# A change to a kernel

A Trainium2 kernel in raw Bass. Each change is traced through the code before it is run; then its result is given, and at the end why.

## The inputs

From the reference program:

~~~python
kernel_name = 'mk_cond_resid_d4_seqx_r4_459fa4'
~~~

The reference program's inputs, by name, type and shape:

~~~text
x: float32 [8, 256, 256]
itok_B_0_63: int32 [8]
itok_B_0_2: int32 [8]
itok_B_0_7: int32 [8]
itok_B_0_6: int32 [8]
L0_cond_W: float32 [64, 256, 256]
L0_cond_b: float32 [64, 256]
L1_cond_W1: float32 [256, 64]
L1_cond_b1: float32 [64]
L1_cond_v: float32 [64]
L2_cond_weight: float32 [8, 256, 256]
L2_cond_bias: float32 [8, 256]
L3_cond_down_w: float32 [8, 256, 128]
L3_cond_down_b: float32 [8, 128]
L3_cond_up_w: float32 [8, 128, 256]
L3_cond_up_b: float32 [8, 256]
L3_cond_ln_g: float32 [8, 256]
L3_cond_ln_b: float32 [8, 256]
~~~

## The kernel

This version passes the check below.

~~~python
from contextlib import ExitStack
import concourse.bass as bass
from concourse import mybir
F32 = mybir.dt.float32
I32 = mybir.dt.int32
ALU = mybir.AluOpType
ACT = mybir.ActivationFunctionType
AX = mybir.AxisListType
P = 128
BATCHES, SEQ, DIM = 8, 256, 256
CH = DIM // P
TB = SEQ // P
ATT = 64
BOT = 128
NTYPES = 3
ROW = CH * DIM
W0_COLS = ROW + CH
W2_COLS = ROW + CH
W3_COLS = CH * BOT + DIM + 1
BU, G, B_ROW = range(3)
ROWS_COLS = 3 * DIM
MASK_COLS = P + 2 * TB
MASKED = 1e30
HUGE = 3e38
EPS = 1e-5
WARMUP = 4
STAGES = 4
STEPS = BATCHES + STAGES - 1
LOOP_FROM, LOOP_TO = 3, 7
def build(nc, xT, w0, w1, b1, v, w2, w3, rows, ids, out):
    with ExitStack() as ctx:
        def sb(name, shape, dt=F32):
            return ctx.enter_context(nc.sbuf_tensor(name, shape, dt))
        def pair(name, shape, dt=F32):
            return [sb(f"{name}{i}", shape, dt) for i in range(2)]
        def bank(name):
            return ctx.enter_context(nc.psum_tensor(name, [P, 512], F32))
        def sem(name):
            return ctx.enter_context(nc.semaphore(name))
        ident = sb("ident", [P, P])
        ones = sb("ones", [P, P])
        masks = sb("masks", [P, NTYPES, MASK_COLS])
        half_neg = sb("half_neg", [P, TB])
        w1_sb = sb("w1_sb", [P, CH, ATT])
        b1_sb = sb("b1_sb", [P, ATT])
        v_sb = sb("v_sb", [P, ATT])
        ids_sb = sb("ids_sb", [1, 4 * BATCHES], I32)
        x0_fm = pair("x0_fm", [P, CH, SEQ])
        w0_sb = pair("w0_sb", [P, W0_COLS])
        w2_sb = pair("w2_sb", [P, W2_COLS])
        w3_sb = pair("w3_sb", [P, W3_COLS])
        rows_sb = pair("rows_sb", [P, ROWS_COLS])
        x1_fm = pair("x1_fm", [P, CH, SEQ])
        x1_tm = pair("x1_tm", [P, TB, DIM])
        pre = pair("pre", [P, TB, ATT])
        att = pair("att", [P, TB, ATT])
        attv = pair("attv", [P, TB, ATT])
        nscore = pair("nscore", [P, TB])
        mask_b = pair("mask_b", [P, MASK_COLS])
        rcount = pair("rcount", [P, TB])
        nbmax = pair("nbmax", [P, TB])
        nbmax_o = pair("nbmax_o", [P, TB])
        dkey = pair("dkey", [P, TB])
        nmasked = pair("nmasked", [P, TB, P])
        nmax = pair("nmax", [P, TB])
        dother = pair("dother", [P, TB])
        prob = pair("prob", [P, TB, P])
        psum_row = pair("psum_row", [P, TB])
        wother = pair("wother", [P, TB])
        rowsum = pair("rowsum", [P, TB])
        rsum = pair("rsum", [P, TB])
        rdenom = pair("rdenom", [P, TB])
        wother_n = pair("wother_n", [P, TB])
        prob_n = pair("prob_n", [P, TB, P])
        prob_t = pair("prob_t", [P, TB, P + 4])
        wother_all = pair("wother_all", [P, SEQ])
        x2_fm = pair("x2_fm", [P, CH, SEQ])
        x3_fm = pair("x3_fm", [P, CH, SEQ])
        z_fm = pair("z_fm", [P, SEQ])
        x3_tm = pair("x3_tm", [P, TB, DIM])
        x3bu = pair("x3bu", [P, TB, DIM])
        x3b = pair("x3b", [P, TB, DIM])
        y_tm = pair("y_tm", [P, TB, DIM])
        stats = pair("stats", [P, TB, 6])
        meanvar = pair("meanvar", [P, TB, 2])
        veps = pair("veps", [P, TB])
        rstd = pair("rstd", [P, TB])
        nmean = pair("nmean", [P, TB])
        n_tm = pair("n_tm", [P, TB, DIM])
        scaled = pair("scaled", [P, TB, DIM])
        out_tm = pair("out_tm", [P, TB, DIM])
        centred = sb("centred", [P, TB, DIM])
        ps_l0 = bank("ps_l0")
        ps_x1 = bank("ps_x1")
        ps_xp = bank("ps_xp")
        ps_du = bank("ps_du")
        ps_pl = bank("ps_pl")
        ps_x3 = bank("ps_x3")
        ps_s = bank("ps_s")
        ps_t = bank("ps_t")
        scores = ps_s[:, 0:SEQ]
        key_sums = ps_s[:, SEQ:SEQ + TB]
        down = ps_du[:, SEQ:2 * SEQ]
        ps_up = [ps_du[:, 0:SEQ], ps_x3[:, 0:SEQ]]
        ps_l2 = [ps_pl[:, 0:SEQ], ps_x1[:, 0:SEQ]]
        ps_l0_halves = [ps_l0[:, 0:SEQ], ps_l0[:, SEQ:2 * SEQ]]
        ps_l0_first = [ps_l0[:, 0:SEQ], ps_du[:, 0:SEQ]]
        ps_l0_second = [ps_pl[:, 0:SEQ], ps_xp[:, 0:SEQ]]
        ps_pool = [x[:, :].rearrange("p (b n) -> p b n", b=TB) for x in (ps_pl, ps_t)]
        ids_in = sem("ids_in")
        consts_in = sem("consts_in")
        x0_in = [sem(f"x0_in{i}") for i in range(2)]
        w0_in = [sem(f"w0_in{i}") for i in range(2)]
        w2_in = [sem(f"w2_in{i}") for i in range(2)]
        rows_in = [sem(f"rows_in{i}") for i in range(2)]
        w3_in = [sem(f"w3_in{i}") for i in range(2)]
        stored = [sem(f"stored{i}") for i in range(2)]
        gp_own = sem("gp_own")
        ident_ready = sem("ident_ready")
        l0_done = sem("l0_done")
        down_done = sem("down_done")
        probt_done = sem("probt_done")
        up_done = sem("up_done")
        pool_done = sem("pool_done")
        ksum_done = sem("ksum_done")
        x1t_done = sem("x1t_done")
        att_done = sem("att_done")
        l2_done = sem("l2_done")
        x3t_done = sem("x3t_done")
        score_done = sem("score_done")
        nbmax_ready = sem("nbmax_ready")
        nbmax_o_ready = sem("nbmax_o_ready")
        dkey_ready = sem("dkey_ready")
        nmask_ready = sem("nmask_ready")
        dother_ready = sem("dother_ready")
        rowsum_ready = sem("rowsum_ready")
        probn_ready = sem("probn_ready")
        wothern_ready = sem("wothern_ready")
        x1fm_ready = sem("x1fm_ready")
        rcount_ready = sem("rcount_ready")
        rsum_ready = sem("rsum_ready")
        veps_ready = sem("veps_ready")
        rdenom_ready = sem("rdenom_ready")
        x2fm_ready = sem("x2fm_ready")
        pre_ready = sem("pre_ready")
        nscore_ready = sem("nscore_ready")
        y_ready = sem("y_ready")
        last_x3bu_ready = sem("last_x3bu_ready")
        stats_ready = sem("stats_ready")
        meanvar_ready = sem("meanvar_ready")
        nmean_ready = sem("nmean_ready")
        x3fm_ready = sem("x3fm_ready")
        x3b_ready = sem("x3b_ready")
        centred_ready = sem("centred_ready")
        last_out_ready = sem("last_out_ready")
        ekey_ready = sem("ekey_ready")
        wother_ready = sem("wother_ready")
        prob_ready = sem("prob_ready")
        z_ready = sem("z_ready")
        x3tm_ready = sem("x3tm_ready")
        probt_ready = sem("probt_ready")
        wall_ready = sem("wall_ready")
        x1tm_ready = sem("x1tm_ready")
        tanh_ready = sem("tanh_ready")
        ntm_ready = sem("ntm_ready")
        mask_ready = sem("mask_ready")
        rstd_ready = sem("rstd_ready")
        x3bu_ready = sem("x3bu_ready")
        scaled_ready = sem("scaled_ready")
        out_ready = sem("out_ready")
        def run(eng, step):
            step(0, LOOP_FROM - 1)
            with eng.Fori(0, (LOOP_TO - LOOP_FROM) // 2) as q:
                step(q, LOOP_FROM)
                step(q, LOOP_FROM + 1)
            step(0, LOOP_TO)
        def batch(q, r):
            if isinstance(q, int) and not 0 <= 2 * q + r < BATCHES:
                return None
            return 2 * q + r, r % 2, q + r // 2
        def upto(b, per_batch=1):
            return b * per_batch + per_batch
        def row_of(p, r):
            return rows_sb[p][:, r * DIM:(r + 1) * DIM].rearrange("p (o d) -> p o d", o=1).to_broadcast([P, TB, DIM])
        def in_step(q, r):
            return [batch(q, r - s) for s in range(STAGES)] + [batch(q, r + 1)]
        HEAD = [batch(0, b) for b in range(3)]
        TAIL = [batch(0, b) for b in range(BATCHES - 3, BATCHES)]
        block = ctx.enter_context(nc.Block())
        @block.sync
        def _(sp):
            def row(table, b, field, n):
                return sp.value_load(table[0:1, bass.ds(b + field * BATCHES, 1)], min_val=0, max_val=n - 1)
            def load_w0(X, early=False):
                b, p, n = X
                i = row(ids if early else ids_sb, b, 0, w0.shape[0])
                if not early:
                    sp.wait_ge(l0_done, upto(b - 2, CH))
                    sp.wait_ge(x1fm_ready, upto(b - 2, CH))
                sp.dma_start(w0_sb[p][:, :], w0[bass.ds(i, 1), :, :].rearrange("o p n -> (o p) n")).then_inc(w0_in[p], 16)
            def load_w2(X, early=False):
                b, p, n = X
                i = row(ids if early else ids_sb, b, 2, w2.shape[0])
                if not early:
                    sp.wait_ge(l2_done, upto(b - 2, CH))
                    sp.wait_ge(x3fm_ready, upto(b - 2, CH))
                sp.dma_start(w2_sb[p][:, :], w2[bass.ds(i, 1), :, :].rearrange("o p n -> (o p) n")).then_inc(w2_in[p], 16)
            def load_w3(X, early=False):
                b, p, n = X
                i = row(ids if early else ids_sb, b, 3, w3.shape[0])
                if not early:
                    sp.wait_ge(y_ready, upto(b - 2, TB))
                sp.dma_start(w3_sb[p][:, :], w3[bass.ds(i, 1), :, :].rearrange("o p n -> (o p) n")).then_inc(w3_in[p], 16)
            def load_rows(X, early=False):
                b, p, n = X
                i = row(ids if early else ids_sb, b, 3, w3.shape[0])
                if not early:
                    sp.wait_ge(scaled_ready, upto(b - 2))
                sp.dma_start(rows_sb[p][:, :], rows[bass.ds(i, 1), :].to_broadcast([P, ROWS_COLS])).then_inc(rows_in[p], 16)
            def store(X):
                b, p, n = X
                sp.wait_ge(out_ready, upto(b))
                sp.dma_start(out[bass.ds(b, 1), :, :, :].rearrange("o p s d -> (o p) s d"), out_tm[p][:, :, :]).then_inc(stored[p], 16)
            b0, b1_, b2 = HEAD
            load_w0(b0, early=True)
            load_w0(b1_, early=True)
            load_w2(b0, early=True)
            sp.wait_ge(ids_in, 16)
            load_w0(b2)
            load_w2(b1_, early=True)
            load_w3(b0, early=True)
            load_rows(b0, early=True)
            def step(q, r):
                A, B, C, D, N = in_step(q, r)
                if N:
                    load_w0(N)
                load_w2(A)
                load_w3(B, early=isinstance(q, int) and B[0] < 2)
                load_rows(B, early=isinstance(q, int) and B[0] < 2)
                if D:
                    store(D)
            run(sp, step)
            t5, t6, t7 = TAIL
            load_w3(t7)
            load_rows(t7)
            store(t5)
            store(t6)
            b, p, n = t7
            for s in range(TB):
                sp.wait_ge(last_out_ready, s + 1)
                sp.dma_start(out[b, :, s, :], out_tm[p][:, s, :]).then_inc(stored[p], 16)
            sp.wait_ge(stored[1 - p], 16 * (BATCHES // 2))
            sp.wait_ge(stored[p], 16 * (BATCHES // 2 - 1 + TB))
        @block.tensor
        def _(pe):
            def l0_half(X, m, banks=ps_l0_halves):
                b, p, n = X
                if m == 0:
                    pe.wait_ge(x0_in[p], (n + 1) * 16)
                    pe.wait_ge(w0_in[p], (n + 1) * 16)
                elif banks is ps_l0_halves:
                    pe.wait_ge(x1fm_ready, CH * b + 1)
                for k in range(CH):
                    mm = nc.tensor.matmul(banks[m], w0_sb[p][:, k * DIM + m * P:k * DIM + (m + 1) * P],
                                          x0_fm[p][:, k, :], start=(k == 0), stop=(k == CH - 1))
                mm.then_inc(l0_done, 1)
            def x1_to_tm(X):
                b, p, n = X
                pe.wait_ge(x1fm_ready, upto(b, CH))
                for k in range(CH):
                    for s in range(TB):
                        mm = nc.tensor.transpose(ps_x1[:, s * DIM + k * P:s * DIM + (k + 1) * P],
                                                 x1_fm[p][:, k, s * P:(s + 1) * P], ident[:, :])
                mm.then_inc(x1t_done, 1)
            def score_layer(X):
                b, p, n = X
                pe.wait_ge(x1fm_ready, upto(b, CH))
                for s in range(TB):
                    for k in range(CH):
                        mm = nc.tensor.matmul(ps_t[:, s * ATT:(s + 1) * ATT], x1_fm[p][:, k, s * P:(s + 1) * P],
                                              w1_sb[:, k, :], start=(k == 0), stop=(k == CH - 1))
                mm.then_inc(att_done, 1)
            def score_rows(X):
                b, p, n = X
                pe.wait_ge(nscore_ready, upto(b, TB))
                for l in range(TB):
                    mm = nc.tensor.transpose(scores[:, l * P:(l + 1) * P], nscore[p][:, l:l + 1].to_broadcast([P, P]), ident[:, :])
                mm.then_inc(score_done, 1)
            def key_sum_rows(X):
                b, p, n = X
                pe.wait_ge(ekey_ready, upto(b))
                pe.wait_ge(nmask_ready, upto(b, TB))
                nc.tensor.matmul(key_sums, ones[:, :], prob_t[p][:, :, P], start=True, stop=True).then_inc(ksum_done, 1)
            def transpose_probs(X):
                b, p, n = X
                pe.wait_ge(wothern_ready, upto(b))
                for j in range(TB):
                    nc.tensor.transpose(ps_xp[:, SEQ + j * P:SEQ + (j + 1) * P], wother_n[p][:, j:j + 1].to_broadcast([P, P]), ident[:, :])
                pe.wait_ge(probn_ready, upto(b, TB))
                for j in range(TB):
                    mm = nc.tensor.transpose(ps_xp[:, j * P:(j + 1) * P], prob_n[p][:, j, :], ident[:, :])
                mm.then_inc(probt_done, 1)
            def pool_half(X, m):
                b, p, n = X
                pe.wait_ge(probt_ready, upto(b))
                for j in range(TB):
                    mm = nc.tensor.matmul(ps_pool[m][:, j, 0:P + 1], x1_tm[p][:, j, m * P:(m + 1) * P],
                                          prob_t[p][:, j, 0:P + 1], start=True, stop=True)
                mm.then_inc(pool_done, 1)
            def l2(X, banks):
                b, p, n = X
                pe.wait_ge(w2_in[p], (n + 1) * 16)
                for k in range(CH):
                    pe.wait_ge(x2fm_ready, TB * CH * b + TB * (k + 1))
                    for m in range(CH):
                        mm = nc.tensor.matmul(banks[m], w2_sb[p][:, k * DIM + m * P:k * DIM + (m + 1) * P],
                                              x2_fm[p][:, k, :], start=(k == 0), stop=(k == CH - 1))
                        if k == CH - 1:
                            mm.then_inc(l2_done, 1)
            def adapter_down(X):
                b, p, n = X
                pe.wait_ge(w3_in[p], (n + 1) * 16)
                for k in range(CH):
                    pe.wait_ge(x3fm_ready, CH * b + k + 1)
                    mm = nc.tensor.matmul(down, w3_sb[p][:, k * BOT:(k + 1) * BOT], x3_fm[p][:, k, :],
                                          start=(k == 0), stop=(k == CH - 1))
                mm.then_inc(down_done, 1)
            def x3_to_tm(X):
                b, p, n = X
                for k in range(CH):
                    pe.wait_ge(x3fm_ready, CH * b + k + 1)
                    for s in range(TB):
                        mm = nc.tensor.transpose(ps_x3[:, s * DIM + k * P:s * DIM + (k + 1) * P],
                                                 x3_fm[p][:, k, s * P:(s + 1) * P], ident[:, :])
                mm.then_inc(x3t_done, 1)
            def adapter_up(X):
                b, p, n = X
                pe.wait_ge(z_ready, upto(b))
                for s in range(TB):
                    if s == 1:
                        pe.wait_ge(x3tm_ready, upto(b))
                    nc.tensor.matmul(ps_up[s], z_fm[p][:, s * P:(s + 1) * P], w3_sb[p][:, CH * BOT:CH * BOT + DIM],
                                     start=True, stop=True).then_inc(up_done, 1)
            pe.wait_ge(ident_ready, 1)
            for _ in range(WARMUP):
                nc.tensor.matmul(ps_x3[:, 0:2 * P], ident[:, :], ident[:, :].rearrange("p (o n) -> p o n", o=1).to_broadcast([P, 2, P]),
                                 start=True, stop=True)
            b0, b1_, b2 = HEAD
            l0_half(b0, 0, ps_l0_first)
            l0_half(b0, 1, ps_l0_first)
            pe.wait_ge(consts_in, 48)
            score_layer(b0)
            x1_to_tm(b0)
            l0_half(b1_, 0, ps_l0_second)
            score_rows(b0)
            l0_half(b1_, 1, ps_l0_second)
            key_sum_rows(b0)
            l0_half(b2, 0)
            x1_to_tm(b1_)
            score_layer(b1_)
            transpose_probs(b0)
            pool_half(b0, 0)
            pool_half(b0, 1)
            score_rows(b1_)
            pe.wait_ge(x1tm_ready, upto(1))
            l2(b0, ps_l2)
            def step(q, r):
                A, B, C, D, N = in_step(q, r)
                l0_half(A, 1)
                key_sum_rows(B)
                adapter_down(C)
                x3_to_tm(C)
                x1_to_tm(A)
                adapter_up(C)
                transpose_probs(B)
                score_layer(A)
                pool_half(B, 0)
                pe.wait_ge(pre_ready, upto(A[0]))
                pool_half(B, 1)
                if N:
                    l0_half(N, 0)
                score_rows(A)
                pe.wait_ge(x1tm_ready, upto(A[0]))
                l2(B, ps_l2)
            run(pe, step)
            t5, t6, t7 = TAIL
            key_sum_rows(t7)
            adapter_down(t6)
            transpose_probs(t7)
            x3_to_tm(t6)
            pool_half(t7, 0)
            pool_half(t7, 1)
            adapter_up(t6)
            l2(t7, ps_l2)
            adapter_down(t7)
            pe.wait_ge(y_ready, upto(t6[0], TB))
            x3_to_tm(t7)
            adapter_up(t7)
        @block.vector
        def _(dve):
            def x1_half(X, m, banks=ps_l0_halves):
                b, p, n = X
                dve.wait_ge(l0_done, CH * b + m + 1)
                nc.vector.scalar_tensor_tensor(x1_fm[p][:, m, :], banks[m], w0_sb[p][:, ROW + m:ROW + m + 1],
                                               x0_fm[p][:, m, :], ALU.add, ALU.add).then_inc(x1fm_ready, 1)
            def score_bias(X):
                b, p, n = X
                dve.wait_ge(att_done, upto(b))
                nc.vector.tensor_tensor(pre[p][:, :, :], ps_t[:, 0:TB * ATT].rearrange("p (s a) -> p s a", s=TB),
                                        b1_sb[:, :].rearrange("p (o a) -> p o a", o=1).to_broadcast([P, TB, ATT]), ALU.add).then_inc(pre_ready, 1)
            def score_sums(X):
                b, p, n = X
                dve.wait_ge(consts_in, 48)
                dve.wait_ge(tanh_ready, upto(b))
                for s in range(TB):
                    nc.vector.tensor_tensor_reduce(attv[p][:, s, :], att[p][:, s, :], v_sb[:, :], -1.0, 0.0,
                                                   ALU.mult, ALU.add, nscore[p][:, s:s + 1]).then_inc(nscore_ready, 1)
            def block_maxima(X):
                b, p, n = X
                dve.wait_ge(mask_ready, upto(b))
                dve.wait_ge(score_done, upto(b))
                nc.vector.reciprocal(rcount[p][:, :], mask_b[p][:, P + TB:P + 2 * TB]).then_inc(rcount_ready, 1)
                nc.vector.tensor_reduce(nbmax[p][:, :], scores.rearrange("p (b l) -> p b l", b=TB), AX.X, ALU.min).then_inc(nbmax_ready, 1)
            def other_maxima(X):
                b, p, n = X
                dve.wait_ge(nbmax_ready, upto(b))
                for j in range(TB):
                    nc.vector.tensor_tensor(nbmax_o[p][:, j:j + 1], nbmax[p][:, 1 - j:2 - j], mask_b[p][:, P + j:P + j + 1], ALU.add).then_inc(nbmax_o_ready, 1)
                dve.wait_ge(nbmax_o_ready, upto(b, TB))
                nc.vector.tensor_tensor(dkey[p][:, :], nbmax[p][:, :], nscore[p][:, :], ALU.subtract).then_inc(dkey_ready, 1)
            def row_maxima(X):
                b, p, n = X
                for j in range(TB):
                    nc.vector.tensor_tensor_reduce(nmasked[p][:, j, :], scores[:, j * P:(j + 1) * P], mask_b[p][:, 0:P],
                                                   1.0, nbmax_o[p][:, j:j + 1], ALU.add, ALU.min, nmax[p][:, j:j + 1]).then_inc(nmask_ready, 1)
                dve.wait_ge(nmask_ready, upto(b, TB))
                nc.vector.tensor_tensor(dother[p][:, :], nmax[p][:, :], nbmax_o[p][:, :], ALU.subtract).then_inc(dother_ready, 1)
            def row_sums(X):
                b, p, n = X
                dve.wait_ge(prob_ready, upto(b, TB))
                dve.wait_ge(wother_ready, upto(b))
                dve.wait_ge(ksum_done, upto(b))
                for j in range(TB):
                    nc.vector.scalar_tensor_tensor(rowsum[p][:, j:j + 1], wother[p][:, j:j + 1], key_sums[:, 1 - j:2 - j],
                                                   psum_row[p][:, j:j + 1], ALU.mult, ALU.add).then_inc(rowsum_ready, 1)
            def row_sums_inverse(X):
                b, p, n = X
                dve.wait_ge(rowsum_ready, upto(b, TB))
                nc.vector.reciprocal(rsum[p][:, :], rowsum[p][:, :]).then_inc(rsum_ready, 1)
            def row_denominators(X):
                b, p, n = X
                dve.wait_ge(rsum_ready, upto(b))
                dve.wait_ge(rcount_ready, upto(b))
                nc.vector.tensor_tensor(rdenom[p][:, :], rsum[p][:, :], rcount[p][:, :], ALU.mult).then_inc(rdenom_ready, 1)
            def normalise(X):
                b, p, n = X
                dve.wait_ge(rdenom_ready, upto(b))
                nc.vector.tensor_tensor(wother_n[p][:, :], wother[p][:, :], rdenom[p][:, :], ALU.mult).then_inc(wothern_ready, 1)
                for j in range(TB):
                    nc.vector.scalar_tensor_tensor(prob_n[p][:, j, :], prob[p][:, j, :], rdenom[p][:, j:j + 1], ident[:, :],
                                                   ALU.mult, ALU.add).then_inc(probn_ready, 1)
            def x2_half(X, m):
                b, p, n = X
                if m == 0:
                    dve.wait_ge(wall_ready, upto(b))
                dve.wait_ge(pool_done, CH * b + m + 1)
                for j in range(TB):
                    nc.vector.scalar_tensor_tensor(x2_fm[p][:, m, j * P:(j + 1) * P], wother_all[p][:, j * P:(j + 1) * P],
                                                   ps_pool[m][:, 1 - j, P:P + 1], ps_pool[m][:, j, 0:P],
                                                   ALU.mult, ALU.add).then_inc(x2fm_ready, 1)
            def x3_half(X, m, banks=ps_l2):
                b, p, n = X
                dve.wait_ge(l2_done, CH * b + m + 1)
                nc.vector.scalar_tensor_tensor(x3_fm[p][:, m, :], banks[m], w2_sb[p][:, ROW + m:ROW + m + 1],
                                               x2_fm[p][:, m, :], ALU.add, ALU.add).then_inc(x3fm_ready, 1)
            def y_block(X, s):
                b, p, n = X
                if s == 0:
                    dve.wait_ge(x3bu_ready, upto(b))
                dve.wait_ge(up_done, TB * b + s + 1)
                nc.vector.tensor_tensor(y_tm[p][:, s, :], ps_up[s], x3bu[p][:, s, :], ALU.add).then_inc(y_ready, 1)
            def y_stats(X, s):
                b, p, n = X
                dve.wait_ge(y_ready, TB * b + s + 1)
                nc.vector.bn_stats(stats[p][:, s, :], y_tm[p][:, s, :]).then_inc(stats_ready, 1)
            def y_mean_var(X):
                b, p, n = X
                for s in range(TB):
                    nc.vector.bn_aggr(meanvar[p][:, s, :], stats[p][:, s, :]).then_inc(meanvar_ready, 1)
            def y_var_eps(X):
                b, p, n = X
                dve.wait_ge(meanvar_ready, upto(b, TB))
                nc.vector.tensor_scalar(veps[p][:, :], meanvar[p][:, :, 1], EPS, None, ALU.add).then_inc(veps_ready, 1)
            def y_shift(X):
                b, p, n = X
                dve.wait_ge(rstd_ready, upto(b))
                nc.vector.scalar_tensor_tensor(nmean[p][:, :], meanvar[p][:, :, 0], -1.0, rstd[p][:, :], ALU.mult, ALU.mult).then_inc(nmean_ready, 1)
            dve.wait_ge(consts_in, 48)
            dve.wait_ge(ident_ready, 1)
            b0, b1_, b2 = HEAD
            x1_half(b0, 0, ps_l0_first)
            x1_half(b0, 1, ps_l0_first)
            score_bias(b0)
            score_sums(b0)
            x1_half(b1_, 0, ps_l0_second)
            block_maxima(b0)
            other_maxima(b0)
            row_maxima(b0)
            x1_half(b1_, 1, ps_l0_second)
            row_sums(b0)
            row_sums_inverse(b0)
            row_denominators(b0)
            normalise(b0)
            score_bias(b1_)
            score_sums(b1_)
            x1_half(b2, 0)
            x2_half(b0, 0)
            x2_half(b0, 1)
            block_maxima(b1_)
            other_maxima(b1_)
            row_maxima(b1_)
            def step_until_pooling(q, r):
                A, B, C, D, N = in_step(q, r)
                x3_half(C, 0)
                x3_half(C, 1)
                x1_half(A, 1)
                if D:
                    dve.wait_ge(stats_ready, upto(D[0], TB))
                row_sums(B)
                if D:
                    y_mean_var(D)
                row_sums_inverse(B)
                if D:
                    y_var_eps(D)
                row_denominators(B)
                normalise(B)
                if D:
                    y_shift(D)
                y_block(C, 0)
                y_block(C, 1)
                y_stats(C, 0)
                score_bias(A)
                y_stats(C, 1)
            def step_from_pooling(q, r):
                A, B, C, D, N = in_step(q, r)
                x2_half(B, 0)
                score_sums(A)
                x2_half(B, 1)
                if N:
                    x1_half(N, 0)
                block_maxima(A)
                other_maxima(A)
                row_maxima(A)
            step_until_pooling(0, LOOP_FROM - 1)
            with dve.Fori(0, (LOOP_TO - LOOP_FROM) // 2) as q:
                for r in (LOOP_FROM, LOOP_FROM + 1):
                    step_from_pooling(q, r - 1)
                    step_until_pooling(q, r)
            step_from_pooling(0, LOOP_TO - 1)
            step_until_pooling(0, LOOP_TO)
            step_from_pooling(0, LOOP_TO)
            t5, t6, t7 = TAIL
            x3_half(t6, 0)
            row_sums(t7)
            x3_half(t6, 1)
            row_sums_inverse(t7)
            row_denominators(t7)
            normalise(t7)
            dve.wait_ge(stats_ready, upto(t5[0], TB))
            y_mean_var(t5)
            y_var_eps(t5)
            y_shift(t5)
            x2_half(t7, 0)
            x2_half(t7, 1)
            y_block(t6, 0)
            y_block(t6, 1)
            y_stats(t6, 0)
            y_stats(t6, 1)
            x3_half(t7, 0)
            x3_half(t7, 1)
            dve.wait_ge(stats_ready, upto(t6[0], TB))
            y_mean_var(t6)
            y_var_eps(t6)
            b, p, n = t7
            dve.wait_ge(rows_in[p], (n + 1) * 16)
            dve.wait_ge(x3tm_ready, upto(b))
            nc.vector.tensor_tensor(x3bu[p][:, :, :], x3_tm[p][:, :, :], row_of(p, BU), ALU.add).then_inc(last_x3bu_ready, 1)
            y_shift(t6)
            dve.wait_ge(last_x3bu_ready, 1)
            for s in range(TB):
                dve.wait_ge(up_done, TB * b + s + 1)
                nc.vector.tensor_tensor(y_tm[p][:, s, :], ps_up[s], x3bu[p][:, s, :], ALU.add).then_inc(y_ready, 1)
            y_stats(t7, 0)
            y_stats(t7, 1)
            dve.wait_ge(stats_ready, upto(b, TB))
            y_mean_var(t7)
            y_var_eps(t7)
            for s in range(TB):
                nc.vector.scalar_tensor_tensor(centred[:, s, :], y_tm[p][:, s, :], meanvar[p][:, s, 0:1], rows_sb[p][:, G * DIM:(G + 1) * DIM],
                                               ALU.subtract, ALU.mult).then_inc(centred_ready, 1)
            dve.wait_ge(centred_ready, TB)
            dve.wait_ge(x3b_ready, upto(b))
            dve.wait_ge(stored[p], 16 * n)
            dve.wait_ge(rstd_ready, upto(b))
            for s in range(TB):
                nc.vector.scalar_tensor_tensor(out_tm[p][:, s, :], centred[:, s, :], rstd[p][:, s:s + 1], x3b[p][:, s, :],
                                               ALU.mult, ALU.add).then_inc(last_out_ready, 1)
        @block.scalar
        def _(act):
            def load_x(X, early=False):
                b, p, n = X
                if not early:
                    act.wait_ge(l0_done, upto(b - 2, CH))
                    act.wait_ge(x1fm_ready, upto(b - 2, CH))
                act.dma_start(x0_fm[p][:, :, :], xT[bass.ds(b, 1), :, :, :].rearrange("o p c s -> (o p) c s")).then_inc(x0_in[p], 16)
            def copy_x1(X):
                b, p, n = X
                act.wait_ge(x1t_done, upto(b))
                nc.scalar.copy(x1_tm[p][:, :, :].rearrange("p s d -> p (s d)"), ps_x1[:, :]).then_inc(x1tm_ready, 1)
            def score_tanh(X):
                b, p, n = X
                act.wait_ge(pre_ready, upto(b))
                nc.scalar.activation(att[p][:, :, :], pre[p][:, :, :], ACT.Tanh).then_inc(tanh_ready, 1)
            def softmax_exps(X):
                b, p, n = X
                act.wait_ge(dkey_ready, upto(b))
                nc.scalar.activation(prob_t[p][:, :, P], dkey[p][:, :], ACT.Exp).then_inc(ekey_ready, 1)
                for j in range(TB):
                    act.wait_ge(nmask_ready, TB * b + j + 1)
                    nc.scalar.activation(prob[p][:, j, :], nmasked[p][:, j, :], ACT.Exp, bias=nmax[p][:, j:j + 1], scale=-1.0,
                                         accum_out=psum_row[p][:, j:j + 1]).then_inc(prob_ready, 1)
                act.wait_ge(dother_ready, upto(b))
                nc.scalar.activation(wother[p][:, :], dother[p][:, :], ACT.Exp).then_inc(wother_ready, 1)
            def copy_probs(X):
                b, p, n = X
                act.wait_ge(probt_done, upto(b))
                nc.scalar.copy(prob_t[p][:, :, 0:P], ps_xp[:, 0:SEQ].rearrange("p (b j) -> p b j", b=TB)).then_inc(probt_ready, 1)
                nc.scalar.copy(wother_all[p][:, :], ps_xp[:, SEQ:2 * SEQ]).then_inc(wall_ready, 1)
            def bottleneck_relu(X):
                b, p, n = X
                act.wait_ge(down_done, upto(b))
                c = CH * BOT + DIM
                nc.scalar.activation(z_fm[p][:, :], down, ACT.Relu, bias=w3_sb[p][:, c:c + 1]).then_inc(z_ready, 1)
            def copy_x3(X):
                b, p, n = X
                act.wait_ge(x3t_done, upto(b))
                nc.scalar.copy(x3_tm[p][:, :, :].rearrange("p s d -> p (s d)"), ps_x3[:, :]).then_inc(x3tm_ready, 1)
            def y_normalise(X):
                b, p, n = X
                act.wait_ge(nmean_ready, upto(b))
                for s in range(TB):
                    a = nc.scalar.activation(n_tm[p][:, s, :], y_tm[p][:, s, :], ACT.Identity,
                                             scale=rstd[p][:, s:s + 1], bias=nmean[p][:, s:s + 1])
                a.then_inc(ntm_ready, 1)
            b0, b1_, b2 = HEAD
            load_x(b0, early=True)
            act.dma_start(w1_sb[:, :, :], w1).then_inc(consts_in, 16)
            act.dma_start(b1_sb[:, :], b1.to_broadcast([P, ATT])).then_inc(consts_in, 16)
            act.dma_start(v_sb[:, :], v.to_broadcast([P, ATT])).then_inc(consts_in, 16)
            act.dma_start(ids_sb[:, :], ids).then_inc(ids_in, 16)
            load_x(b1_, early=True)
            load_x(b2)
            copy_x1(b0)
            score_tanh(b0)
            softmax_exps(b0)
            copy_x1(b1_)
            score_tanh(b1_)
            copy_probs(b0)
            softmax_exps(b1_)
            def step(q, r):
                A, B, C, D, N = in_step(q, r)
                if N:
                    load_x(N)
                bottleneck_relu(C)
                copy_x3(C)
                copy_x1(A)
                copy_probs(B)
                if D:
                    y_normalise(D)
                score_tanh(A)
                softmax_exps(A)
            run(act, step)
            t5, t6, t7 = TAIL
            bottleneck_relu(t6)
            copy_probs(t7)
            copy_x3(t6)
            y_normalise(t5)
            bottleneck_relu(t7)
            copy_x3(t7)
            y_normalise(t6)
        @block.gpsimd
        def _(pool):
            own = 0
            def made(ins):
                nonlocal own
                own += 1
                ins.then_inc(gp_own, 1)
                pool.wait_ge(gp_own, own)
            made(nc.gpsimd.memset(ones[:, :], 1.0))
            nc.gpsimd.affine_select(out=ident[:, :], in_=ones[:, :], pattern=[[-1, P]], compare_op=ALU.is_equal,
                                    fill=0.0, base=0, channel_multiplier=1).then_inc(ident_ready, 1)
            made(nc.gpsimd.memset(masks[:, :, :], 0.0))
            nc.gpsimd.memset(half_neg[:, :], -0.5)
            part = [masks[:, k, 0:P] for k in range(NTYPES)]
            nc.gpsimd.affine_select(out=part[0], in_=part[0], pattern=[[-1, P]], compare_op=ALU.is_ge,
                                    fill=MASKED, base=0, channel_multiplier=1)
            nc.gpsimd.affine_select(out=part[1], in_=part[1], pattern=[[1, P]], compare_op=ALU.is_ge,
                                    fill=MASKED, base=0, channel_multiplier=-1)
            nc.gpsimd.affine_select(out=part[2], in_=part[2], pattern=[[1, P]], compare_op=ALU.not_equal,
                                    fill=MASKED, base=0, channel_multiplier=-1)
            nc.gpsimd.memset(masks[:, 0, P:P + 1], MASKED)
            nc.gpsimd.memset(masks[:, 1, P + 1:P + 2], MASKED)
            for j in range(TB):
                c = P + TB + j
                nc.gpsimd.iota(masks[:, 0, c:c + 1], pattern=[[1, 1]], base=j * P + 1, channel_multiplier=1,
                               allow_small_or_imprecise_dtypes=True)
                nc.gpsimd.iota(masks[:, 1, c:c + 1], pattern=[[1, 1]], base=SEQ - j * P, channel_multiplier=-1,
                               allow_small_or_imprecise_dtypes=True)
                last = nc.gpsimd.memset(masks[:, 2, c:c + 1], float(SEQ - 1))
            made(last)
            pool.wait_ge(ids_in, 16)
            def choose_mask(X, early=False):
                b, p, n = X
                if not early:
                    pool.wait_ge(nmask_ready, upto(b - 2, TB))
                kind = pool.value_load(ids_sb[0:1, bass.ds(b + BATCHES, 1)], min_val=0, max_val=NTYPES - 1)
                nc.gpsimd.tensor_copy(mask_b[p][:, :], masks[:, bass.ds(kind, 1), :].rearrange("p o n -> p (o n)")).then_inc(mask_ready, 1)
            def y_rstd(X):
                b, p, n = X
                pool.wait_ge(veps_ready, upto(b))
                nc.gpsimd.tensor_tensor(rstd[p][:, :], veps[p][:, :], half_neg[:, :], ALU.pow).then_inc(rstd_ready, 1)
            def x3_plus_row(X, r, total, ready):
                b, p, n = X
                nc.gpsimd.tensor_tensor(total[p][:, :, :], x3_tm[p][:, :, :], row_of(p, r), ALU.add).then_inc(ready, 1)
            def up_residual(X):
                b, p, n = X
                pool.wait_ge(rows_in[p], (n + 1) * 16)
                pool.wait_ge(x3tm_ready, upto(b))
                x3_plus_row(X, BU, x3bu, x3bu_ready)
            def scale_n(X):
                b, p, n = X
                pool.wait_ge(ntm_ready, upto(b))
                nc.gpsimd.tensor_tensor(scaled[p][:, :, :], n_tm[p][:, :, :], row_of(p, G), ALU.mult).then_inc(scaled_ready, 1)
            def output(X):
                b, p, n = X
                pool.wait_ge(scaled_ready, upto(b))
                pool.wait_ge(x3b_ready, upto(b))
                if not isinstance(b, int) or b >= 2:
                    pool.wait_ge(stored[p], n * 16)
                nc.gpsimd.tensor_tensor(out_tm[p][:, :, :], scaled[p][:, :, :], x3b[p][:, :, :], ALU.add).then_inc(out_ready, 1)
            b0, b1_, b2 = HEAD
            choose_mask(b0, early=True)
            choose_mask(b1_, early=True)
            choose_mask(b2)
            def step(q, r):
                A, B, C, D, N = in_step(q, r)
                if D:
                    x3_plus_row(D, B_ROW, x3b, x3b_ready)
                    y_rstd(D)
                if N:
                    choose_mask(N)
                up_residual(C)
                if D:
                    scale_n(D)
                    output(D)
            run(pool, step)
            t5, t6, t7 = TAIL
            x3_plus_row(t5, B_ROW, x3b, x3b_ready)
            y_rstd(t5)
            up_residual(t6)
            scale_n(t5)
            output(t5)
            x3_plus_row(t6, B_ROW, x3b, x3b_ready)
            y_rstd(t6)
            pool.wait_ge(out_ready, upto(t5[0]))
            pool.wait_ge(rows_in[t7[1]], (t7[2] + 1) * 16)
            pool.wait_ge(x3tm_ready, upto(t7[0]))
            x3_plus_row(t7, B_ROW, x3b, x3b_ready)
            y_rstd(t7)
            scale_n(t6)
            output(t6)
def kernel(x, itok_B_0_63, itok_B_0_2, itok_B_0_7, itok_B_0_6, L0_cond_W, L0_cond_b, L1_cond_W1, L1_cond_b1, L1_cond_v,
           L2_cond_weight, L2_cond_bias, L3_cond_down_w, L3_cond_down_b, L3_cond_up_w, L3_cond_up_b, L3_cond_ln_g, L3_cond_ln_b):
    import numpy as np
    import concourse.bacc as bacc
    from concourse.bass_utils import run_bass_kernel_spmd
    def rows(w):
        n, d, m = w.shape
        return w.reshape(n, d // P, P, m).transpose(0, 2, 1, 3).reshape(n, P, -1)
    a = {k: np.asarray(v) for k, v in dict(
        x=x, W0=L0_cond_W, b0=L0_cond_b, W1=L1_cond_W1, b1=L1_cond_b1, v=L1_cond_v, W2=L2_cond_weight, b2=L2_cond_bias,
        Wd=L3_cond_down_w, bd=L3_cond_down_b, Wu=L3_cond_up_w, bu=L3_cond_up_b, g=L3_cond_ln_g, b=L3_cond_ln_b).items()}
    host = {
        "xT": rows(a["x"].transpose(0, 2, 1)).reshape(BATCHES, P, CH, SEQ),
        "w0": np.concatenate([rows(a["W0"]), rows(a["b0"][:, :, None])], axis=2),
        "w1": rows(a["W1"][None]).reshape(P, CH, ATT),
        "b1": a["b1"].reshape(1, ATT),
        "v": a["v"].reshape(1, ATT),
        "w2": np.concatenate([rows(a["W2"].transpose(0, 2, 1)), rows(a["b2"][:, :, None])], axis=2),
        "w3": np.concatenate([rows(a["Wd"]), a["Wu"], a["bd"][:, :, None]], axis=2),
        "rows": np.concatenate([a["bu"], a["g"], a["b"]], axis=1),
        "ids": np.concatenate([np.asarray(i) for i in (itok_B_0_63, itok_B_0_2, itok_B_0_7, itok_B_0_6)]).reshape(1, 4 * BATCHES),
    }
    nc = bacc.Bacc("TRN2", target_bir_lowering=False, num_devices=1)
    arrays, args = {}, []
    for name, arr in host.items():
        arr = np.ascontiguousarray(arr)
        arrays[f"{name}_dram"] = arr
        args.append(nc.dram_tensor(f"{name}_dram", arr.shape, mybir.dt.from_np(arr.dtype), kind="ExternalInput").ap())
    args.append(nc.dram_tensor("out_dram", (BATCHES, P, TB, DIM), F32, kind="ExternalOutput").ap())
    build(nc, *args)
    r = run_bass_kernel_spmd(nc, [arrays], core_ids=[0])
    got = r.results[0]["out_dram"]
    return got.transpose(0, 2, 1, 3).reshape(BATCHES, SEQ, DIM)
~~~

## The check

Each version is built for the chip and then run in the instruction-level simulator with its race detector on. The run must end, and the outputs must be finite and agree with the reference within bounds. A version can fail by a data race, a semaphore race, a deadlock, NaN or inf, wrong values, a read of memory that it has not written, or a refusal by the build. The simulator fills memory that was never written with NaN and refuses most reads of bytes that still belong to an earlier tile.

## Change 1, to the kernel above

~~~diff
--- before.py
+++ after.py
@@ -89,7 +89,7 @@
         n_tm = pair("n_tm", [P, TB, DIM])
         scaled = pair("scaled", [P, TB, DIM])
         out_tm = pair("out_tm", [P, TB, DIM])
-        centred = sb("centred", [P, TB, DIM])
+        centred = pair("centred", [P, TB, DIM])
         ps_l0 = bank("ps_l0")
         ps_x1 = bank("ps_x1")
         ps_xp = bank("ps_xp")
@@ -102,6 +102,7 @@
         key_sums = ps_s[:, SEQ:SEQ + TB]
         down = ps_du[:, SEQ:2 * SEQ]
         ps_up = [ps_du[:, 0:SEQ], ps_x3[:, 0:SEQ]]
+        ps_up_last = [ps_du[:, 0:SEQ], ps_l0[:, 0:SEQ]]
         ps_l2 = [ps_pl[:, 0:SEQ], ps_x1[:, 0:SEQ]]
         ps_l0_halves = [ps_l0[:, 0:SEQ], ps_l0[:, SEQ:2 * SEQ]]
         ps_l0_first = [ps_l0[:, 0:SEQ], ps_du[:, 0:SEQ]]
@@ -145,7 +146,7 @@
         pre_ready = sem("pre_ready")
         nscore_ready = sem("nscore_ready")
         y_ready = sem("y_ready")
-        last_x3bu_ready = sem("last_x3bu_ready")
+        x3bu_ready = sem("x3bu_ready")
         stats_ready = sem("stats_ready")
         meanvar_ready = sem("meanvar_ready")
         nmean_ready = sem("nmean_ready")
@@ -165,7 +166,6 @@
         ntm_ready = sem("ntm_ready")
         mask_ready = sem("mask_ready")
         rstd_ready = sem("rstd_ready")
-        x3bu_ready = sem("x3bu_ready")
         scaled_ready = sem("scaled_ready")
         out_ready = sem("out_ready")
         def run(eng, step):
@@ -333,13 +333,13 @@
                         mm = nc.tensor.transpose(ps_x3[:, s * DIM + k * P:s * DIM + (k + 1) * P],
                                                  x3_fm[p][:, k, s * P:(s + 1) * P], ident[:, :])
                 mm.then_inc(x3t_done, 1)
-            def adapter_up(X):
+            def adapter_up(X, banks=ps_up):
                 b, p, n = X
                 pe.wait_ge(z_ready, upto(b))
                 for s in range(TB):
-                    if s == 1:
+                    if s == 1 and banks is ps_up:
                         pe.wait_ge(x3tm_ready, upto(b))
-                    nc.tensor.matmul(ps_up[s], z_fm[p][:, s * P:(s + 1) * P], w3_sb[p][:, CH * BOT:CH * BOT + DIM],
+                    nc.tensor.matmul(banks[s], z_fm[p][:, s * P:(s + 1) * P], w3_sb[p][:, CH * BOT:CH * BOT + DIM],
                                      start=True, stop=True).then_inc(up_done, 1)
             pe.wait_ge(ident_ready, 1)
             for _ in range(WARMUP):
@@ -395,7 +395,7 @@
             adapter_down(t7)
             pe.wait_ge(y_ready, upto(t6[0], TB))
             x3_to_tm(t7)
-            adapter_up(t7)
+            adapter_up(t7, ps_up_last)
         @block.vector
         def _(dve):
             def x1_half(X, m, banks=ps_l0_halves):
@@ -473,12 +473,17 @@
                 dve.wait_ge(l2_done, CH * b + m + 1)
                 nc.vector.scalar_tensor_tensor(x3_fm[p][:, m, :], banks[m], w2_sb[p][:, ROW + m:ROW + m + 1],
                                                x2_fm[p][:, m, :], ALU.add, ALU.add).then_inc(x3fm_ready, 1)
-            def y_block(X, s):
+            def up_residual(X):
+                b, p, n = X
+                dve.wait_ge(rows_in[p], (n + 1) * 16)
+                dve.wait_ge(x3tm_ready, upto(b))
+                nc.vector.tensor_tensor(x3bu[p][:, :, :], x3_tm[p][:, :, :], row_of(p, BU), ALU.add).then_inc(x3bu_ready, 1)
+            def y_block(X, s, banks=ps_up):
                 b, p, n = X
                 if s == 0:
                     dve.wait_ge(x3bu_ready, upto(b))
                 dve.wait_ge(up_done, TB * b + s + 1)
-                nc.vector.tensor_tensor(y_tm[p][:, s, :], ps_up[s], x3bu[p][:, s, :], ALU.add).then_inc(y_ready, 1)
+                nc.vector.tensor_tensor(y_tm[p][:, s, :], banks[s], x3bu[p][:, s, :], ALU.add).then_inc(y_ready, 1)
             def y_stats(X, s):
                 b, p, n = X
                 dve.wait_ge(y_ready, TB * b + s + 1)
@@ -491,6 +496,11 @@
                 b, p, n = X
                 dve.wait_ge(meanvar_ready, upto(b, TB))
                 nc.vector.tensor_scalar(veps[p][:, :], meanvar[p][:, :, 1], EPS, None, ALU.add).then_inc(veps_ready, 1)
+            def centre_and_scale(X):
+                b, p, n = X
+                for s in range(TB):
+                    nc.vector.scalar_tensor_tensor(centred[p][:, s, :], y_tm[p][:, s, :], meanvar[p][:, s, 0:1],
+                                                   rows_sb[p][:, G * DIM:(G + 1) * DIM], ALU.subtract, ALU.mult).then_inc(centred_ready, 1)
             def y_shift(X):
                 b, p, n = X
                 dve.wait_ge(rstd_ready, upto(b))
@@ -536,6 +546,7 @@
                 normalise(B)
                 if D:
                     y_shift(D)
+                up_residual(C)
                 y_block(C, 0)
                 y_block(C, 1)
                 y_stats(C, 0)
@@ -581,29 +592,26 @@
             dve.wait_ge(stats_ready, upto(t6[0], TB))
             y_mean_var(t6)
             y_var_eps(t6)
+            centre_and_scale(t6)
             b, p, n = t7
             dve.wait_ge(rows_in[p], (n + 1) * 16)
-            dve.wait_ge(x3tm_ready, upto(b))
-            nc.vector.tensor_tensor(x3bu[p][:, :, :], x3_tm[p][:, :, :], row_of(p, BU), ALU.add).then_inc(last_x3bu_ready, 1)
-            y_shift(t6)
-            dve.wait_ge(last_x3bu_ready, 1)
-            for s in range(TB):
-                dve.wait_ge(up_done, TB * b + s + 1)
-                nc.vector.tensor_tensor(y_tm[p][:, s, :], ps_up[s], x3bu[p][:, s, :], ALU.add).then_inc(y_ready, 1)
+            dve.wait_ge(x3t_done, upto(b))
+            nc.vector.tensor_tensor(x3bu[p][:, :, :], ps_x3[:, :].rearrange("p (s d) -> p s d", s=TB), row_of(p, BU),
+                                    ALU.add).then_inc(x3bu_ready, 1)
+            y_block(t7, 0, ps_up_last)
+            y_block(t7, 1, ps_up_last)
             y_stats(t7, 0)
             y_stats(t7, 1)
             dve.wait_ge(stats_ready, upto(b, TB))
             y_mean_var(t7)
             y_var_eps(t7)
-            for s in range(TB):
-                nc.vector.scalar_tensor_tensor(centred[:, s, :], y_tm[p][:, s, :], meanvar[p][:, s, 0:1], rows_sb[p][:, G * DIM:(G + 1) * DIM],
-                                               ALU.subtract, ALU.mult).then_inc(centred_ready, 1)
-            dve.wait_ge(centred_ready, TB)
+            centre_and_scale(t7)
+            dve.wait_ge(centred_ready, 2 * TB)
             dve.wait_ge(x3b_ready, upto(b))
             dve.wait_ge(stored[p], 16 * n)
             dve.wait_ge(rstd_ready, upto(b))
             for s in range(TB):
-                nc.vector.scalar_tensor_tensor(out_tm[p][:, s, :], centred[:, s, :], rstd[p][:, s:s + 1], x3b[p][:, s, :],
+                nc.vector.scalar_tensor_tensor(out_tm[p][:, s, :], centred[p][:, s, :], rstd[p][:, s:s + 1], x3b[p][:, s, :],
                                                ALU.mult, ALU.add).then_inc(last_out_ready, 1)
         @block.scalar
         def _(act):
@@ -686,8 +694,14 @@
             copy_x3(t6)
             y_normalise(t5)
             bottleneck_relu(t7)
+            b, p, n = t6
+            act.wait_ge(rstd_ready, upto(b))
+            act.wait_ge(centred_ready, TB)
+            for s in range(TB):
+                a = nc.scalar.activation(n_tm[p][:, s, :], centred[p][:, s, :], ACT.Identity, scale=rstd[p][:, s:s + 1])
+            a.then_inc(ntm_ready, 1)
+            act.wait_ge(x3bu_ready, upto(t7[0]))
             copy_x3(t7)
-            y_normalise(t6)
         @block.gpsimd
         def _(pool):
             own = 0
@@ -729,14 +743,11 @@
                 b, p, n = X
                 pool.wait_ge(veps_ready, upto(b))
                 nc.gpsimd.tensor_tensor(rstd[p][:, :], veps[p][:, :], half_neg[:, :], ALU.pow).then_inc(rstd_ready, 1)
-            def x3_plus_row(X, r, total, ready):
-                b, p, n = X
-                nc.gpsimd.tensor_tensor(total[p][:, :, :], x3_tm[p][:, :, :], row_of(p, r), ALU.add).then_inc(ready, 1)
-            def up_residual(X):
+            def output_residual(X):
                 b, p, n = X
                 pool.wait_ge(rows_in[p], (n + 1) * 16)
                 pool.wait_ge(x3tm_ready, upto(b))
-                x3_plus_row(X, BU, x3bu, x3bu_ready)
+                nc.gpsimd.tensor_tensor(x3b[p][:, :, :], x3_tm[p][:, :, :], row_of(p, B_ROW), ALU.add).then_inc(x3b_ready, 1)
             def scale_n(X):
                 b, p, n = X
                 pool.wait_ge(ntm_ready, upto(b))
@@ -755,30 +766,29 @@
             def step(q, r):
                 A, B, C, D, N = in_step(q, r)
                 if D:
-                    x3_plus_row(D, B_ROW, x3b, x3b_ready)
+                    output_residual(D)
                     y_rstd(D)
                 if N:
                     choose_mask(N)
-                up_residual(C)
                 if D:
                     scale_n(D)
                     output(D)
             run(pool, step)
             t5, t6, t7 = TAIL
-            x3_plus_row(t5, B_ROW, x3b, x3b_ready)
+            output_residual(t5)
             y_rstd(t5)
-            up_residual(t6)
             scale_n(t5)
             output(t5)
-            x3_plus_row(t6, B_ROW, x3b, x3b_ready)
             y_rstd(t6)
+            output_residual(t6)
             pool.wait_ge(out_ready, upto(t5[0]))
-            pool.wait_ge(rows_in[t7[1]], (t7[2] + 1) * 16)
-            pool.wait_ge(x3tm_ready, upto(t7[0]))
-            x3_plus_row(t7, B_ROW, x3b, x3b_ready)
+            output_residual(t7)
             y_rstd(t7)
-            scale_n(t6)
-            output(t6)
+            b, p, n = t6
+            pool.wait_ge(ntm_ready, upto(b))
+            pool.wait_ge(x3b_ready, upto(b))
+            pool.wait_ge(stored[p], n * 16)
+            nc.gpsimd.tensor_tensor(out_tm[p][:, :, :], n_tm[p][:, :, :], x3b[p][:, :, :], ALU.add).then_inc(out_ready, 1)
 def kernel(x, itok_B_0_63, itok_B_0_2, itok_B_0_7, itok_B_0_6, L0_cond_W, L0_cond_b, L1_cond_W1, L1_cond_b1, L1_cond_v,
            L2_cond_weight, L2_cond_bias, L3_cond_down_w, L3_cond_down_b, L3_cond_up_w, L3_cond_up_b, L3_cond_ln_g, L3_cond_ln_b):
     import numpy as np
~~~

### Trace

1. Hunks in order.
 - `centred` becomes a pair: 2 KiB more per partition.
 - `ps_up_last` aliases `ps_du[:, 0:SEQ]` and `ps_l0[:, 0:SEQ]`.
 - Semaphore `last_x3bu_ready` goes; `x3bu_ready` moves up in the declarations.
 - PE `adapter_up` takes `banks`; t7 uses `ps_up_last` and skips the `x3tm_ready` wait.
 - DVE gains `up_residual` (writes `x3bu[p]`, increments `x3bu_ready`); `y_block` takes `banks`.
 - DVE gains `centre_and_scale` (writes `centred[p]`, increments `centred_ready`).
 - `step_until_pooling` gains `up_residual(C)` before `y_block(C, 0)`.
 - DVE tail: `centre_and_scale(t6)` added, t7's `x3bu` read from `ps_x3`, `y_shift(t6)` removed.
 - ACT tail: t6 normalised from `centred`, then a wait on `x3bu_ready` before `copy_x3(t7)`.
 - Pool: `up_residual` and `x3_plus_row` removed, `output_residual` added, all step and tail calls altered.

2. `x3bu_ready` producers in the loop. Steps run r = 2, then 3 to 6 in the loop, then 7. `in_step` gives C = r - 2, so C = 0 at r = 2, C = 1 at r = 3, C = 4 at r = 6 and C = 5 at r = 7. Each makes one `up_residual(C)` on DVE with `.then_inc(x3bu_ready, 1)`. After r = 7 the count is 6. For C = 0, `y_block` waits for 1, just incremented; for C = 5 it waits for 6. The loop's counts agree.

3. Can `up_residual(C)` in a step block for ever? It waits `rows_in` and `x3tm_ready >= C + 1`. `load_rows` for C was issued in the previous step as B. `copy_x3(C)` needs `x3_to_tm(C)`, which needs `x3fm_ready`, given by `x3_half(C, ...)` at the head of the same DVE step. PE's earlier `key_sum_rows(B)` needs the previous step's products only. ACT issues `copy_x3(C)` before `copy_probs(B)`. Nothing upstream needs an instruction behind `up_residual(C)`, so no cycle there.

4. Do `x3bu`, `x3_tm` and `rows_sb` get overwritten early? `x3bu[p]` for batch C was last read by `y_block(C - 2, ...)`, whose `y_ready` DVE waited on in `y_stats`. `x3_tm[p]` is rewritten by ACT after its `y_normalise(C - 2)`; that waited on `nmean_ready`, which follows DVE's `y_block(C - 2)` waits, hence the completed `x3bu`. `load_rows` waits `scaled_ready`, downstream of the same chain. The moved read of `row_of(p, BU)` is therefore covered.

5. Tail, t6 = 6. Who writes `x3bu[0]` for batch 6? The Pool line `up_residual(t6)` is deleted by the last hunk. DVE's tail prints `x2_half(t7, 0)`, `x2_half(t7, 1)`, then `y_block(t6, 0)`. Does a hunk insert `up_residual(t6)` between? The step hunk is `-536,6 +546,7` and leaves an offset of 11; the next hunk is `-581,29 +592,26`, again offset 11. No line is added between them, and the region after `run`-like steps up to `stats_ready` of t6 is unchanged. The tail therefore has no `up_residual(t6)`.

6. The wait that results. `y_block(t6, 0)` runs `dve.wait_ge(x3bu_ready, upto(b))`, which is a wait for 7. The count is 6 from step 2. The only remaining increment is `nc.vector.tensor_tensor(x3bu[p][:, :, :], ps_x3[:, :]...).then_inc(x3bu_ready, 1)` for t7, later in DVE's own program. The Trainium skill's architecture page says each engine has its own instruction stream with one program counter, so DVE cannot reach that line while the earlier wait holds. The wait is never met.

7. Does something else increment `x3bu_ready`? Pool's `output_residual` increments `x3b_ready`, a different semaphore. ACT only waits on `x3bu_ready`. PE touches neither. No other producer exists. Other engines then stop too: PE at `pe.wait_ge(y_ready, upto(t6[0], TB))` wants 14 with 12 given, and ACT's t6 block wants `rstd_ready` 7, whose `veps_ready` never comes.

8. Remaining places, briefly. `ps_up_last[1]` in `ps_l0`: the last readers were `x1_half` of batch 7, long before, and PE's `y_ready` wait follows them in DVE. `ps_x3` read by DVE and then by `copy_x3(t7)`: ACT waits `x3bu_ready >= 8`, after the DVE read, so the bank is not shared at once. The DVE operand has one PSUM input and one SBUF input, which is legal.

9. `centred_ready`: t6 gives 2, t7 gives 2; ACT waits 2 and DVE waits 4, in one engine's order. `output_residual(t7)` rewrites `x3b[1]` after `out_ready >= 6`, so t5's reader is done. The `x3bu_ready` name is still declared once. `centred` grows by 2 KiB per partition, a small growth.

10. Weighing. The loop steps and the new tail banks trace clean. The t6 residual lost its producer, so DVE stops on a count of 6 against 7 on every schedule. Stale data from `x3bu[0]` is never read, because the wait precedes the read. The forecast is a hang in the tail, with no earlier fault found.

Verdict before the run: it deadlocks (chance of passing: 3 in 100).

### Result

The version deadlocked.

~~~text
DeadlockException: Deadlock detected!
simulate(): machine quiescent with 15 timeline(s) still parked — deadlock:
  Core 0: DVE waits for an instruction of its own.
  The program has branches, so an instruction said to be still to come may never run.
  Core 0: DVE is stuck at I-1378 (EventSemaphore, just before kernel.py:486): x3bu_ready (Sem144) is 6 and must be >= 7. DVE I-1399 (TensorTensor, kernel.py:599) would add 1, but comes 13 instructions after this wait, on the same engine.
  Core 0: PE is stuck at I-945 (Matmult, kernel.py:325): x3fm_ready (Sem148) is 14 and must be >= 15. DVE I-1387 (TensorScalarPtr, kernel.py:474) would add 1, but comes 5 instructions after I-1378, where DVE is stuck; 1 more instruction would add to it.
  Core 0: SP is stuck at I-527 (DMACopy, kernel.py:223): out_ready (Sem165) is 6 and must be >= 7. PL I-1842 (TensorTensor, kernel.py:791) would add 1, but comes 7 instructions after I-1829, where PL is stuck.
  Core 0: ACT is stuck at I-1608 (Activation, kernel.py:651): down_done (Sem117) is 7 and must be >= 8. PE I-947 (Matmult, kernel.py:325) would add 1, but comes 1 instruction after I-945, where PE is stuck.
  Core 0: PL is stuck at I-1829 (TensorTenso
~~~

## Trying a fix

Steps 5 and 6 found this: DVE I-1378 is the wait of `y_block(t6, 0)`, with `x3bu_ready` at 6 against 7, and I-1399 is t7's own add. The repair needs `up_residual(t6)` on DVE before that wait. The message is cut in the Pool line.

~~~diff
--- before.py
+++ after.py
@@ -584,4 +584,5 @@
             x2_half(t7, 0)
             x2_half(t7, 1)
+            up_residual(t6)
             y_block(t6, 0)
             y_block(t6, 1)
~~~

The new call raises `x3bu_ready` to 7 and t7's add makes 8, the count ACT awaits. Its `x3tm_ready` wait for 7 needs only `copy_x3(t6)`, which depends on nothing behind it in DVE. Its `rows_in` wait also covers the row read in `centre_and_scale(t6)`. The risk is a tail fault hidden by the hang: the new order around `ps_x3`, `n_tm` and `x3b`. Recounting those waits shows no gap, so a pass is likely. Chance of passing: 93 in 100.

The patched version passed the check.

The pass confirms that the seventh increment was the missing one, and that no later fault stops the tail or spoils its values in the simulator; the patched version was not run on a chip. The patch cures the fault: batch 6 again gets its `x3bu[0]`, written on DVE as the change intended. It gives up no part of the change, and the printed code shows no other call that needs mending.

## Why change 1 failed

The deciding rule is that an engine runs one instruction stream with its own program counter, from the Trainium skill's architecture page: a wait cannot be met by an increment behind it in that stream. Before the change, Pool's `up_residual(t6)` supplied batch 6's residual and its increment from another engine. The skill's page on hangs lists unsatisfiable waits as a cause, so the unpatched version would hang on a chip too (not run).

The trace in hindsight. Steps 5 and 6 decided it, and they hold.

Step 7 misplaces two of the stops that follow. "PE at `pe.wait_ge(y_ready, upto(t6[0], TB))`" is false: PE parks earlier, in `adapter_down(t7)`, with `x3fm_ready` at 14 and 15 needed, because `x3_half(t7, 0)` lies behind the stuck wait. "ACT's t6 block wants `rstd_ready` 7" is false as ACT's stop: it parks before that, in `bottleneck_relu(t7)`, with `down_done` at 7 and 8 needed.

Two smaller slips change nothing in the verdict. Step 1's "all step and tail calls altered" is false: `y_rstd(D)`, `choose_mask(N)`, `scale_n(t5)` and `output(t5)`, among others, stay as they were. Step 3's "`load_rows` for C was issued in the previous step as B" is false for C = 0 at r = 2, whose load is `load_rows(b0, early=True)`, issued before the first step.

The patched version keeps the `ps_l0` alias, the `ps_x3` read and the `centred_ready` counts, and its pass settles those doubts in the simulator.

To carry over. When a per-batch producer moves from one engine to another, check that each call deleted from the old engine's tail has a counterpart that can run before the wait that needs it, and count the semaphore up to each wait in the tail.
